# PSUM layout of the scatter windows and the PE/DVE handshake around them in a two-layer GNN kernel

A Trainium2 kernel in raw Bass, reviewed for correctness before it was run.

## The reference

~~~python
import numpy as np
import jax
import jax.numpy as jnp
def _softmax(x, axis=-1):
    return jax.nn.softmax(x, axis=axis)
def _gelu(x):
    return jax.nn.gelu(x, approximate=True)
def _silu(x):
    return jax.nn.silu(x)
def _sigmoid(x):
    return jax.nn.sigmoid(x)
def _layernorm(x, axis=-1, eps=1e-05):
    m = jnp.mean(x, axis=axis, keepdims=True)
    v = jnp.var(x, axis=axis, keepdims=True)
    return (x - m) / jnp.sqrt(v + eps)
def _scatter_add(tgt, idx, src, axis=0):
    return tgt.at[idx].add(src)
def _segment_sum(src, seg, n):
    return jax.ops.segment_sum(src, seg, n)
kernel_name = 'mk_gnn_preln_d2_gnn_r8_002305'
def setup_inputs(seed: int=0):
    np.random.seed(seed)
    _w = jnp.asarray
    def _rec_inputs():
        import jax
        import jax.numpy as jnp
        _gk = jax.random.key(seed)
        x = -0.0005121 + 1.001 * jax.random.normal(jax.random.fold_in(_gk, 1), (12500, 32), jnp.float32)
        src = jax.random.randint(jax.random.fold_in(_gk, 2), (200000,), 0, 12500, jnp.int32)
        dst = jax.random.randint(jax.random.fold_in(_gk, 3), (200000,), 0, 12500, jnp.int32)
        _o = jnp.argsort(dst, stable=True)
        src = src[_o]
        dst = dst[_o]
        edge_attr_32 = 0.000216709 + 1.00012 * jax.random.normal(jax.random.fold_in(_gk, 12), (200000, 32), jnp.float32)
        edge_attr_4 = 0.000714719 + 1.00021 * jax.random.normal(jax.random.fold_in(_gk, 13), (200000, 4), jnp.float32)
        return (x, src, dst, edge_attr_32, edge_attr_4)
    x, src, dst, edge_attr_32, edge_attr_4 = _rec_inputs()
    def _L0_gnn_setup():
        import jax, jax.numpy as jnp
        import numpy as np
        MUL = 8
        N_NODES = 12500
        N_EDGES = 100000
        EDGE_DIM = 32
        MLP_DIM = 64
        W_NUMEL = 4 * MUL * MUL
        ALPHA = 0.25
        C110 = 1.0 / np.sqrt(3.0)
        SI_SCALE = 1.0 / np.sqrt(MUL)
        key = jax.random.key(seed)
        ks = jax.random.split(key, 10)
        node_attr = jax.random.normal(ks[0], (N_NODES, 4 * MUL), dtype=jnp.float32)
        edge_index = jax.random.randint(ks[1], (2, N_EDGES), 0, N_NODES, dtype=jnp.int64)
        edge_sh = jax.random.normal(ks[2], (N_EDGES, 4), dtype=jnp.float32)
        edge_feat = jax.random.normal(ks[3], (N_EDGES, EDGE_DIM), dtype=jnp.float32)
        W1 = jax.random.normal(ks[4], (EDGE_DIM, MLP_DIM), dtype=jnp.float32) / np.sqrt(EDGE_DIM)
        b1 = jnp.zeros((MLP_DIM,), dtype=jnp.float32)
        W2 = jax.random.normal(ks[5], (MLP_DIM, W_NUMEL), dtype=jnp.float32) / np.sqrt(MLP_DIM)
        b2 = jnp.zeros((W_NUMEL,), dtype=jnp.float32)
        si_w0 = jax.random.normal(ks[6], (MUL, MUL), dtype=jnp.float32)
        si_w1 = jax.random.normal(ks[7], (MUL, MUL), dtype=jnp.float32)
        return {'node_attr': node_attr, 'edge_index': edge_index, 'edge_sh': edge_sh, 'edge_feat': edge_feat, 'W1': W1, 'b1': b1, 'W2': W2, 'b2': b2, 'si_w0': si_w0, 'si_w1': si_w1}
    _L0_gnn_all = _L0_gnn_setup()
    _L0_gnn_in = {k: v for k, v in _L0_gnn_all.items() if k in ('W1', 'b1', 'W2', 'b2', 'si_w0', 'si_w1')}
    del _L0_gnn_all
    def _L1_gnn_setup():
        import jax, jax.numpy as jnp
        import numpy as np
        N_NODES = 12500
        N_EDGES = 200000
        D_FEAT = 32
        key = jax.random.key(seed)
        k_feat, k_src, k_dst = jax.random.split(key, 3)
        feat = jax.random.normal(k_feat, (N_NODES, D_FEAT), dtype=jnp.float32)
        eps = jnp.zeros((1,), dtype=jnp.float32)
        edge_src = jax.random.randint(k_src, (N_EDGES,), 0, N_NODES, dtype=jnp.int32)
        edge_dst = jax.random.randint(k_dst, (N_EDGES,), 0, N_NODES, dtype=jnp.int32)
        return {'feat': feat, 'eps': eps, 'edge_src': edge_src, 'edge_dst': edge_dst}
    _L1_gnn_all = _L1_gnn_setup()
    _L1_gnn_in = {k: v for k, v in _L1_gnn_all.items() if k in ('eps',)}
    del _L1_gnn_all
    return {'x': x, 'src': src, 'dst': dst, 'edge_attr_32': edge_attr_32, 'edge_attr_4': edge_attr_4, 'L0_gnn_W1': _L0_gnn_in['W1'], 'L0_gnn_b1': _L0_gnn_in['b1'], 'L0_gnn_W2': _L0_gnn_in['W2'], 'L0_gnn_b2': _L0_gnn_in['b2'], 'L0_gnn_si_w0': _L0_gnn_in['si_w0'], 'L0_gnn_si_w1': _L0_gnn_in['si_w1'], 'L1_gnn_eps': _L1_gnn_in['eps']}
def reference(x, src, dst, edge_attr_32, edge_attr_4, L0_gnn_W1, L0_gnn_b1, L0_gnn_W2, L0_gnn_b2, L0_gnn_si_w0, L0_gnn_si_w1, L1_gnn_eps):
    import jax
    import jax.numpy as jnp
    def _L0_gnn_ref(node_attr, edge_index, edge_sh, edge_feat, W1, b1, W2, b2, si_w0, si_w1):
        import jax, jax.numpy as jnp
        import numpy as np
        MUL = 8
        N_NODES = 12500
        N_EDGES = 100000
        EDGE_DIM = 32
        MLP_DIM = 64
        W_NUMEL = 4 * MUL * MUL
        ALPHA = 0.25
        C110 = 1.0 / np.sqrt(3.0)
        SI_SCALE = 1.0 / np.sqrt(MUL)
        n = node_attr.shape[0]
        e = edge_sh.shape[0]
        h = jax.nn.relu(edge_feat @ W1 + b1)
        w = (h @ W2 + b2).reshape(e, 4, MUL, MUL)
        w_000, w_011, w_101, w_110 = (w[:, 0], w[:, 1], w[:, 2], w[:, 3])
        s = node_attr[:, :MUL]
        v = node_attr[:, MUL:].reshape(n, MUL, 3)
        src, dst = (edge_index[0], edge_index[1])
        s_e = s[src]
        v_e = v[src]
        sh0 = edge_sh[:, 0]
        sh1 = edge_sh[:, 1:4]
        m0 = ALPHA * (jnp.einsum('ei,eio->eo', s_e * sh0[:, None], w_000) + C110 * jnp.einsum('eim,em,eio->eo', v_e, sh1, w_110))
        m1 = ALPHA * (jnp.einsum('ei,em,eio->eom', s_e, sh1, w_011) + jnp.einsum('eim,eio->eom', v_e * sh0[:, None, None], w_101))
        out0 = jax.ops.segment_sum(m0, dst, num_segments=n)
        out1 = jax.ops.segment_sum(m1.reshape(e, MUL * 3), dst, num_segments=n).reshape(n, MUL, 3)
        out0 = out0 + SI_SCALE * (s @ si_w0)
        out1 = out1 + SI_SCALE * jnp.einsum('nim,io->nom', v, si_w1)
        return jnp.concatenate([out0, out1.reshape(n, MUL * 3)], axis=-1)
    def _L1_gnn_ref(feat, eps, edge_src, edge_dst):
        import jax, jax.numpy as jnp
        import numpy as np
        N_NODES = 12500
        N_EDGES = 200000
        D_FEAT = 32
        neigh = jax.ops.segment_sum(feat[edge_src], edge_dst, num_segments=feat.shape[0])
        return (1.0 + eps) * feat + neigh
    edge_index = jnp.stack([src, dst])
    h = jnp.maximum(_layernorm(x, axis=-1), 0.0)
    x = x + _L0_gnn_ref(h, edge_index, edge_attr_4, edge_attr_32, L0_gnn_W1, L0_gnn_b1, L0_gnn_W2, L0_gnn_b2, L0_gnn_si_w0, L0_gnn_si_w1)
    h = jnp.maximum(_layernorm(x, axis=-1), 0.0)
    x = x + _L1_gnn_ref(h, L1_gnn_eps, src, dst)
    return x
_drawn_inputs = setup_inputs
def setup_inputs(seed=0):
    import zlib
    import numpy as np
    out = dict(_drawn_inputs(seed))
    spreads = {'L0_gnn_b1': (0.0, 0.1), 'L0_gnn_b2': (0.0, 0.1)}
    factors = {}
    for name, (base, spread) in spreads.items():
        noise = np.random.default_rng([zlib.crc32(name.encode()), seed]).standard_normal(out[name].shape)
        drawn = base * np.exp(spread * noise) if base else spread * noise
        out[name] = jnp.asarray(drawn.astype(out[name].dtype))
    for name, factor in factors.items():
        out[name] = (out[name] * factor).astype(out[name].dtype)
    return out
~~~

## The kernel before

This version failed with a data race:

~~~text
PsumBankConflict: PSUM bank conflict (core 0): DVE READ(win_ps) and the earlier PE WRITE(win_ps) both use PSUM bank 6, partitions 0-31, and nothing orders them: the earlier instruction is PE instruction #93 and engine DVE is only synchronized with PE instructions through #78. Two engines may not access one 2048-byte PSUM bank within the same 32-partition quadrant at the same time, reads included and whether or not their bytes overlap (here partitions 0-31 on PE and 0-31 on DVE): the bank is one single-ported RAM per partition and the hardware does not arbitrate. On trn2 the NEFF runs to completion and NRT reports TRAINIUM_NC_ERROR_TYPE_PSUM_COLLISION (NRT_EXEC_COMPLETED_WITH_ERR, code 1004), a colliding read can return corrupted data and a colliding Activation or DVE write is mostly dropped; measured for every pairing of a PE write, an Activation read or write and a DVE read or write in one block, clean across quadrants and across banks. Order the two with a semaphore wait, or put them on different banks. (neuron-cc's scheduler fences such pairs, in a pass concourse does not run; Tile serializes the accesses to each PSUM bank.)
Prior Instruction I-887 :  PE Matmult out=[dt.float32@win_ps_set+128:[[256, 32], [1, 128]]] in=[dt.float32@onehot1_set+512:[[1024, 128], [1, 128]], dt.float32@msg1_set+128:[[256, 128], [1, 32]]] start_tensor_calc=False stop_tensor_calc=False tile_size=(128, 32) tile_position=(0, 0) 
[cut]
~~~

~~~python
from contextlib import ExitStack
import numpy as np
import concourse.bass as bass
from concourse import mybir
from concourse.alu_op_type import AluOpType as ALU
F32 = mybir.dt.float32
I32 = mybir.dt.int32
ACT = mybir.ActivationFunctionType
AX = mybir.AxisListType
P = 128
N_NODES, D = 12500, 32
N_EDGES, D_EDGE, D_MLP, MUL = 200000, 32, 64, 8
SLOTS = -(-N_NODES // P)
NODES = SLOTS * P
TILES = 8
GROUP = TILES * P
QUAD = TILES // 2 * P
GROUPS = 2 * -(-N_EDGES // (2 * GROUP))
EDGES = GROUPS * GROUP
PAIRS = GROUPS // 2
WIN = P
W_NUMEL = 4 * MUL * MUL
ALPHA = 0.25
C110 = 1.0 / float(np.sqrt(3.0))
SI_SCALE = 1.0 / float(np.sqrt(MUL))
EPS = 1e-5
CHUNK = 16
CHUNKS = -(-SLOTS // CHUNK)
def build(nc, x, src, dst_groups, dst_tiles, edge_t, sh, w1, b1, w2, b2, si0, si1, eps, out):
    table_1 = nc.dram_tensor("table_1", (NODES, D), F32).ap()
    table_2 = nc.dram_tensor("table_2", (NODES, D), F32).ap()
    group_table = nc.dram_tensor("group_table", (GROUPS * 2,), I32).ap()
    ctx = ExitStack()
    with ctx:
        def sb(name, shape, dt=F32):
            return ctx.enter_context(nc.sbuf_tensor(name, shape, dt))
        def ps(name, shape):
            return ctx.enter_context(nc.psum_tensor(name, shape, F32))
        def sem(name):
            return ctx.enter_context(nc.semaphore(name))
        x_nm = sb("x_nm", [P, SLOTS, D])
        h_nm = sb("h_nm", [P, SLOTS, D])
        scratch = sb("scratch", [P, SLOTS, D])
        stat = sb("stat", [P, 4, SLOTS])
        eps_ln = sb("eps_ln", [P, 1])
        eps_gin = sb("eps_gin", [P, 1])
        one_plus_eps = sb("one_plus_eps", [P, 1])
        iota_i = sb("iota_i", [P, P], I32)
        iota = sb("iota", [P, P])
        identity = sb("identity", [P, P])
        w1_sb = sb("w1_sb", [D_EDGE, D_MLP])
        b1_sb = sb("b1_sb", [D_MLP, 1])
        w2_sb = sb("w2_sb", [D_MLP + 1, W_NUMEL])
        si_sb = sb("si_sb", [P, P])
        h_t = sb("h_t", [P, 2, P])
        dst_g = sb("dst_g", [PAIRS, 2, GROUP], I32)
        lo_hi = sb("lo_hi", [PAIRS, 2, 2])
        base_flag = sb("base_flag", [PAIRS, 2, 2], I32)
        table = sb("table", [P, GROUPS, 2], I32)
        flags = sb("flags", [1, GROUPS])
        ones_row = sb("ones_row", [1, GROUPS])
        far_upto = sb("far_upto", [1, GROUPS])
        past = sb("past", [PAIRS, 2])
        far_rounds = sb("far_rounds", [1, GROUPS], I32)
        dst_i = sb("dst_i", [P, GROUPS * TILES], I32)
        dst_loc = sb("dst_loc", [P, GROUPS * TILES])
        idx = [sb(f"idx{j}", [P, TILES], I32) for j in range(2)]
        z = [sb(f"z{j}", [P, TILES, D]) for j in range(2)]
        sh_sb = [sb(f"sh{j}", [P, TILES, 4]) for j in range(2)]
        edge_sb = [sb(f"edge{j}", [D_EDGE, GROUP]) for j in range(2)]
        hid = [sb(f"hid{q}", [D_MLP + 1, QUAD]) for q in range(2)]
        onehot = [sb(f"onehot{j}", [P, TILES, WIN]) for j in range(2)]
        msg = [sb(f"msg{j}", [P, TILES, D]) for j in range(2)]
        u = sb("u", [P, TILES, 2 * MUL])
        v_sh = sb("v_sh", [P, TILES, MUL, 3])
        prod_a = [sb(f"prod_a{q}", [P, 4, MUL, 2 * MUL]) for q in range(2)]
        prod_bc = [sb(f"prod_bc{q}", [P, 4, 4, MUL, MUL]) for q in range(2)]
        sums = sb("sums", [P, TILES, 4, MUL])
        p_sh = sb("p_sh", [P, TILES, 3, MUL])
        far = sb("far", [P, TILES])
        onehot_far = sb("onehot_far", [P, TILES, WIN])
        rows_of = [slice(k * D, (k + 1) * D) for k in range(2)]
        acc_sb = sb("acc_sb", [2 * D, NODES + WIN])
        acc = [acc_sb[rows_of[k], :] for k in range(2)]
        hid_ps = [ps(f"hid_ps{q}", [P, QUAD]) for q in range(2)]
        w_ps = [ps(f"w_ps{q}", [P, 4, W_NUMEL]) for q in range(2)]
        win_ps = ps("win_ps", [P, 2, WIN])
        far_ps = ps("far_ps", [P, WIN])
        s_x = sem("s_x")
        s_weights = sem("s_weights")
        s_dst = sem("s_dst")
        s_group_out = sem("s_group_out")
        s_group_in = sem("s_group_in")
        s_si = sem("s_si")
        s_iota = sem("s_iota")
        s_iota_f = sem("s_iota_f")
        s_ident = sem("s_ident")
        s_zero = sem("s_zero")
        s_ones = sem("s_ones")
        s_lo_hi = sem("s_lo_hi")
        s_past = sem("s_past")
        s_w2 = sem("s_w2")
        s_inv = sem("s_inv")
        s_flags = sem("s_flags")
        s_eps = sem("s_eps")
        s_base = sem("s_base")
        s_tables = sem("s_tables")
        s_ln = sem("s_ln")
        s_sq = sem("s_sq")
        s_std = sem("s_std")
        s_h = sem("s_h")
        s_table = [sem("s_table1"), sem("s_table2")]
        s_ht = sem("s_ht")
        s_ht_sb = sem("s_ht_sb")
        s_si_mm = sem("s_si_mm")
        s_x1 = sem("s_x1")
        s_nm = [sem("s_nm1"), sem("s_nm2")]
        s_nm_add = [sem("s_nm_add1"), sem("s_nm_add2")]
        s_x3 = sem("s_x3")
        s_out = sem("s_out")
        s_idx = [[sem(f"s_idx{k}{j}") for j in range(2)] for k in range(2)]
        s_z = [[sem(f"s_z{k}{j}") for j in range(2)] for k in range(2)]
        s_sh = [sem(f"s_sh{j}") for j in range(2)]
        s_edge = [sem(f"s_edge{j}") for j in range(2)]
        s_hid_mm = sem("s_hid_mm")
        s_hid = sem("s_hid")
        s_w_mm = sem("s_w_mm")
        s_onehot = [sem(f"s_onehot{k}") for k in range(2)]
        s_vsh = sem("s_vsh")
        s_u = sem("s_u")
        s_prod_bc = sem("s_prod_bc")
        s_prod = sem("s_prod")
        s_sum_bc = sem("s_sum_bc")
        s_sum_a = sem("s_sum_a")
        s_q = sem("s_q")
        s_msg = sem("s_msg")
        s_win = [sem(f"s_win{k}") for k in range(2)]
        s_acc = [sem(f"s_acc{k}") for k in range(2)]
        s_started = sem("s_started")
        s_far_done = sem("s_far_done")
        s_far_dst = [sem(f"s_far_dst{k}") for k in range(2)]
        s_far_onehot = [sem(f"s_far_onehot{k}") for k in range(2)]
        s_far_win = [sem(f"s_far_win{k}") for k in range(2)]
        s_far_acc = [sem(f"s_far_acc{k}") for k in range(2)]
        block = ctx.enter_context(nc.Block())
        @block.sync
        def _(sp):
            sp.dma_start(x_nm[:, :, :], x).then_inc(s_x, 16)
            sp.dma_start(eps_gin[:, :], eps.to_broadcast([P, 1])).then_inc(s_weights, 16)
            sp.dma_start(w1_sb[:, :], w1).then_inc(s_weights, 16)
            sp.dma_start(b1_sb[:, :], b1).then_inc(s_weights, 16)
            sp.dma_start(w2_sb[0:D_MLP, :], w2).then_inc(s_weights, 16)
            sp.dma_start(w2_sb[D_MLP:D_MLP + 1, :], b2).then_inc(s_weights, 16)
            sp.dma_start(dst_g[:, :, :], dst_groups).then_inc(s_dst, 16)
            sp.dma_start(dst_i[:, :], dst_tiles).then_inc(s_dst, 16)
            sp.wait_ge(s_zero, 1)
            for b in range(P // MUL):
                sp.dma_start(si_sb[b * MUL:(b + 1) * MUL, b * MUL:(b + 1) * MUL],
                             si0 if b % 4 == 0 else si1).then_inc(s_si, 16)
            def loads(g, i, j, first):
                if not first:
                    sp.wait_ge(s_z[0][j], 16 * TILES * i)
                sp.dma_start(idx[j][:, :], src[g, :, :]).then_inc(s_idx[0][j], 16)
                if not first:
                    sp.wait_ge(s_hid_mm, 2 * g - 2)
                sp.dma_start(edge_sb[j][:, :], edge_t[g, :, :]).then_inc(s_edge[j], 16)
                if not first:
                    sp.wait_ge(s_msg, g - 1)
                sp.dma_start(sh_sb[j][:, :, :], sh[g, :, :, :]).then_inc(s_sh[j], 16)
            for j in range(2):
                loads(j, 0, j, True)
            sp.wait_ge(s_h, 1)
            sp.dma_start(table_1.rearrange("(p s) d -> p s d", s=SLOTS), h_nm[:, :, :])\
              .then_inc(s_table[0], 16)
            sp.wait_ge(s_base, 2)
            sp.dma_start(group_table.rearrange("(p n) -> p n", n=4),
                         base_flag[:, :, :].rearrange("p a b -> p (a b)")).then_inc(s_group_out, 16)
            sp.wait_ge(s_group_out, 16)
            sp.dma_start(table[:, :, :].rearrange("p a b -> p (a b)"),
                         group_table.partition_broadcast(P)).then_inc(s_group_in, 16)
            with sp.Fori(1, PAIRS) as i:
                for j in range(2):
                    loads(2 * i + j, i, j, False)
            for j in range(2):
                sp.wait_ge(s_z[0][j], 16 * TILES * PAIRS)
                sp.dma_start(idx[j][:, :], src[j, :, :]).then_inc(s_idx[1][j], 16)
            sp.wait_ge(s_h, 2)
            sp.dma_start(table_2.rearrange("(p s) d -> p s d", s=SLOTS), h_nm[:, :, :])\
              .then_inc(s_table[1], 16)
            with sp.Fori(1, PAIRS) as i:
                for j in range(2):
                    sp.wait_ge(s_z[1][j], 16 * TILES * i)
                    sp.dma_start(idx[j][:, :], src[2 * i + j, :, :]).then_inc(s_idx[1][j], 16)
            for c in range(CHUNKS):
                a, b = c * CHUNK, min((c + 1) * CHUNK, SLOTS)
                sp.wait_ge(s_nm_add[1], c + 1)
                sp.dma_start(out[:, a:b, :], x_nm[:, a:b, :]).then_inc(s_out, 16)
            sp.wait_ge(s_out, 16 * CHUNKS)
        @block.gpsimd
        def _(pool):
            pool.iota(iota_i[:, :], pattern=[[1, P]], base=0, channel_multiplier=0).then_inc(s_iota, 1)
            pool.memset(identity[:, :], 0.0).then_inc(s_ident, 1)
            pool.memset(si_sb[:, :], 0.0).then_inc(s_zero, 1)
            pool.wait_ge(s_ident, 1)
            pool.affine_select(out=identity[:, :], in_=identity[:, :], compare_op=ALU.not_equal,
                               fill=1.0, base=0, pattern=[[-1, P]], channel_multiplier=1)\
                .then_inc(s_ident, 1)
            pool.memset(acc_sb[:, :], 0.0).then_inc(s_zero, 1)
            def gather(k, table_dram, i, j):
                pool.wait_ge(s_idx[k][j], 16 * (i + 1))
                pool.sem_inc(s_started, 1)
                for t in range(TILES):
                    pool.indirect_dma_start(
                        out=z[j][:, t, :], out_offset=None, in_=table_dram,
                        in_offset=bass.IndirectOffsetOnAxis(ap=idx[j][:, t:t + 1], axis=0),
                    ).then_inc(s_z[k][j], 16)
            pool.wait_ge(s_table[0], 16)
            for j in range(2):
                gather(0, table_1, 0, j)
            with pool.Fori(1, PAIRS) as i:
                for j in range(2):
                    pool.wait_ge(s_prod, 2 * (2 * i + j) - 2)
                    gather(0, table_1, i, j)
            pool.wait_ge(s_table[1], 16)
            for j in range(2):
                gather(1, table_2, 0, j)
            with pool.Fori(1, PAIRS) as i:
                for j in range(2):
                    pool.wait_ge(s_win[1], 2 * i + j - 1)
                    gather(1, table_2, i, j)
        @block.scalar
        def _(act):
            def norm(k):
                act.wait_ge(s_ln, 3 * k + 2)
                act.activation(scratch[:, :, :], h_nm[:, :, :], ACT.Square).then_inc(s_sq, 1)
                act.wait_ge(s_ln, 3 * k + 3)
                act.wait_ge(s_eps, 1)
                act.activation(stat[:, 2, :], stat[:, 1, :], ACT.Sqrt, bias=eps_ln[:, :],
                               scale=1.0 / D).then_inc(s_std, 1)
            norm(0)
            for n in range(-(-SLOTS // 4)):
                rows = min(4, SLOTS - 4 * n) * D
                act.wait_ge(s_ht, n + 1)
                if n >= 2:
                    act.wait_ge(s_si_mm, n - 1)
                act.activation(h_t[0:rows, n % 2, :], hid_ps[n % 2][0:rows, 0:P], ACT.Copy,
                               scale=SI_SCALE).then_inc(s_ht_sb, 1)
            act.wait_ge(s_weights, 80)
            act.wait_ge(s_ones, 2)
            def hidden(g, first):
                for q in range(2):
                    act.wait_ge(s_hid_mm, 2 * g + q + 1)
                    if not first:
                        act.wait_ge(s_w_mm, 2 * g + q - 1)
                    act.activation(hid[q][0:D_MLP, :], hid_ps[q][0:D_MLP, :], ACT.Relu,
                                   bias=b1_sb[:, :]).then_inc(s_hid, 1)
            hidden(0, True)
            hidden(1, False)
            with act.Fori(1, PAIRS) as i:
                for j in range(2):
                    hidden(2 * i + j, False)
            norm(1)
        @block.tensor
        def _(pe):
            def scatter(k, gg, j, rows):
                flag = pe.value_load(table[0:1, gg, 1:2], min_val=0, max_val=1)
                with pe.If(flag):
                    done = pe.value_load(far_rounds[0:1, bass.ds(gg, 1)], min_val=0, max_val=GROUPS * SLOTS)
                    with pe.Fori(0, SLOTS) as w:
                        pe.wait_ge(s_far_onehot[k], done + w + 1)
                        pe.wait_ge(s_far_acc[k], done + w)
                        for t in range(TILES):
                            mm = pe.matmul(far_ps[rows_of[k], :], rows[:, t, :], onehot_far[:, t, :],
                                           start=(t == 0), stop=(t == TILES - 1))
                        mm.then_inc(s_far_win[k], 1)
                for t in range(TILES):
                    mm = pe.matmul(win_ps[rows_of[k], j, :], rows[:, t, :], onehot[j][:, t, :],
                                   start=(t == 0), stop=(t == TILES - 1))
                mm.then_inc(s_win[k], 1)
            def to_node_major(k):
                for c in range(CHUNKS):
                    if c >= 2:
                        pe.wait_ge(s_nm_add[k], c - 1)
                    nm = w_ps[c % 2][:, 0:2, :].rearrange("p a (s d) -> p (a s) d", d=D)
                    for s in range(c * CHUNK, min((c + 1) * CHUNK, SLOTS)):
                        mm = pe.matmul(nm[:, s % CHUNK, :], acc[k][:, s:NODES:SLOTS],
                                       identity[rows_of[k], rows_of[k]], start=True, stop=True)
                    mm.then_inc(s_nm[k], 1)
            pe.wait_ge(s_ident, 2)
            pe.wait_ge(s_h, 1)
            pe.wait_ge(s_si, 16 * (P // MUL))
            n_fours = -(-SLOTS // 4)
            def self_product(n):
                rows = min(4, SLOTS - 4 * n) * D
                c = n // 4
                nm = w_ps[c % 2][:, 0:2, :].rearrange("p a d -> p (a d)")
                pe.wait_ge(s_ht_sb, n + 1)
                if n % 4 == 0 and c >= 2:
                    pe.wait_ge(s_x1, c - 1)
                pe.matmul(nm[:, (n % 4) * P:(n % 4) * P + rows], h_t[0:rows, n % 2, :],
                          si_sb[0:rows, 0:rows], start=True, stop=True).then_inc(s_si_mm, 1)
            for n in range(n_fours):
                rows = min(4, SLOTS - 4 * n) * D
                if n >= 2:
                    pe.wait_ge(s_ht_sb, n - 1)
                pe.transpose(hid_ps[n % 2][0:rows, 0:P],
                             h_nm[:, 4 * n:4 * n + rows // D, :].rearrange("p s d -> p (s d)"),
                             identity[:, :]).then_inc(s_ht, 1)
                if n >= 1:
                    self_product(n - 1)
            self_product(n_fours - 1)
            pe.wait_ge(s_w2, 3)
            pe.wait_ge(s_weights, 80)
            def weights(g, i, j, first):
                pe.wait_ge(s_edge[j], 16 * (i + 1))
                for q in range(2):
                    if first:
                        pe.wait_ge(s_ht_sb, n_fours)
                    else:
                        pe.wait_ge(s_hid, 2 * g + q - 1)
                    pe.matmul(hid_ps[q][0:D_MLP, :], w1_sb[:, :],
                              edge_sb[j][:, q * QUAD:(q + 1) * QUAD],
                              start=True, stop=True).then_inc(s_hid_mm, 1)
                for q in range(2):
                    pe.wait_ge(s_hid, 2 * g + q + 1)
                    if first:
                        pe.wait_ge(s_x1, CHUNKS)
                    else:
                        pe.wait_ge(s_prod, 2 * g + q - 1)
                    for t in range(4):
                        mm = pe.matmul(w_ps[q][:, t, :], hid[q][:, t * P:(t + 1) * P], w2_sb[:, :],
                                       start=True, stop=True)
                    mm.then_inc(s_w_mm, 1)
            pe.wait_ge(s_tables, 2)
            weights(0, 0, 0, True)
            weights(1, 0, 1, False)
            pe.wait_ge(s_msg, 1)
            scatter(0, 0, 0, msg[0])
            with pe.Fori(1, PAIRS) as i:
                for j in range(2):
                    g = 2 * i + j
                    weights(g, i, j, False)
                    pe.wait_ge(s_msg, g)
                    scatter(0, g - 1, 1 - j, msg[1 - j])
            pe.wait_ge(s_msg, GROUPS)
            scatter(0, GROUPS - 1, 1, msg[1])
            pe.wait_ge(s_acc[0], GROUPS)
            to_node_major(0)
            def neighbours(g, i, j, first):
                pe.wait_ge(s_z[1][j], 16 * TILES * (i + 1))
                pe.wait_ge(s_onehot[1], g + 1)
                if not first:
                    pe.wait_ge(s_acc[1], g - 1)
                scatter(1, g, j, z[j])
            for j in range(2):
                neighbours(j, 0, j, True)
            with pe.Fori(1, PAIRS) as i:
                for j in range(2):
                    neighbours(2 * i + j, i, j, False)
            pe.wait_ge(s_acc[1], GROUPS)
            to_node_major(1)
        @block.vector
        def _(dve):
            def norm(k):
                dve.tensor_reduce(stat[:, 0, :], x_nm[:, :, :], AX.X, ALU.add).then_inc(s_ln, 1)
                dve.wait_ge(s_ln, 3 * k + 1)
                dve.scalar_tensor_tensor(
                    out=h_nm[:, :, :], in0=stat[:, 0, :].unsqueeze(2).broadcast_to([P, SLOTS, D]),
                    scalar=-1.0 / D, in1=x_nm[:, :, :], op0=ALU.mult, op1=ALU.add).then_inc(s_ln, 1)
                dve.wait_ge(s_sq, k + 1)
                dve.tensor_reduce(stat[:, 1, :], scratch[:, :, :], AX.X, ALU.add).then_inc(s_ln, 1)
                dve.wait_ge(s_std, k + 1)
                dve.reciprocal(stat[:, 3, :], stat[:, 2, :]).then_inc(s_inv, 1)
                dve.wait_ge(s_inv, k + 1)
                dve.scalar_tensor_tensor(
                    out=h_nm[:, :, :], in0=h_nm[:, :, :], scalar=0.0,
                    in1=stat[:, 3, :].unsqueeze(2).broadcast_to([P, SLOTS, D]),
                    op0=ALU.max, op1=ALU.mult).then_inc(s_h, 1)
            dve.memset(eps_ln[:, :], EPS).then_inc(s_eps, 1)
            dve.memset(ones_row[:, :], 1.0).then_inc(s_eps, 1)
            for q in range(2):
                dve.memset(hid[q][D_MLP:D_MLP + 1, :], 1.0).then_inc(s_ones, 1)
            dve.wait_ge(s_x, 16)
            norm(0)
            dve.wait_ge(s_dst, 32)
            dve.tensor_reduce(lo_hi[:, :, 0], dst_g[:, :, :], AX.X, ALU.min).then_inc(s_lo_hi, 1)
            dve.tensor_reduce(lo_hi[:, :, 1], dst_g[:, :, :], AX.X, ALU.max).then_inc(s_lo_hi, 1)
            dve.wait_ge(s_lo_hi, 2)
            dve.scalar_tensor_tensor(out=past[:, :], in0=lo_hi[:, :, 1], scalar=float(-WIN),
                                     in1=lo_hi[:, :, 0], op0=ALU.add, op1=ALU.subtract)\
               .then_inc(s_past, 1)
            dve.tensor_copy(base_flag[:, :, 0], lo_hi[:, :, 0]).then_inc(s_base, 1)
            dve.wait_ge(s_past, 1)
            dve.tensor_scalar(base_flag[:, :, 1], past[:, :], 0.0, None, ALU.is_ge).then_inc(s_base, 1)
            dve.wait_ge(s_weights, 80)
            part_a = w2_sb[:, 0:2 * MUL * MUL].rearrange("k (o i) -> k o i", i=2 * MUL)
            dve.tensor_scalar(part_a[:, :, MUL:], part_a[:, :, MUL:], ALPHA * C110, None, ALU.mult)\
               .then_inc(s_w2, 1)
            dve.tensor_scalar(part_a[:, :, 0:MUL], part_a[:, :, 0:MUL], ALPHA, None, ALU.mult)\
               .then_inc(s_w2, 1)
            dve.tensor_scalar(w2_sb[:, 2 * MUL * MUL:], w2_sb[:, 2 * MUL * MUL:], ALPHA, None, ALU.mult)\
               .then_inc(s_w2, 1)
            dve.tensor_scalar(one_plus_eps[:, :], eps_gin[:, :], 1.0, None, ALU.add).then_inc(s_eps, 1)
            dve.wait_ge(s_iota, 1)
            dve.tensor_copy(iota[:, :], iota_i[:, :]).then_inc(s_iota_f, 1)
            dve.wait_ge(s_group_in, 16)
            dve.tensor_tensor(dst_loc[:, :].rearrange("p (g t) -> p g t", t=TILES),
                              dst_i[:, :].rearrange("p (g t) -> p g t", t=TILES),
                              table[:, :, 0:1].broadcast_to([P, GROUPS, TILES]), ALU.subtract)\
               .then_inc(s_tables, 1)
            dve.tensor_scalar(flags[:, :], table[0:1, :, 1], float(SLOTS), None, ALU.mult)\
               .then_inc(s_flags, 1)
            dve.wait_ge(s_flags, 1)
            dve.wait_ge(s_eps, 2)
            dve.tensor_tensor_scan(far_upto[:, :], ones_row[:, :], flags[:, :], 0.0, ALU.mult, ALU.add)\
               .then_inc(s_flags, 1)
            dve.wait_ge(s_flags, 2)
            dve.tensor_tensor(far_rounds[:, :], far_upto[:, :], flags[:, :], ALU.subtract)\
               .then_inc(s_tables, 1)
            for c in range(CHUNKS):
                a, b = c * CHUNK, min((c + 1) * CHUNK, SLOTS)
                dve.wait_ge(s_si_mm, min(4 * (c + 1), -(-SLOTS // 4)))
                nm = w_ps[c % 2][:, 0:2, :].rearrange("p a (s d) -> p (a s) d", d=D)
                dve.tensor_tensor(x_nm[:, a:b, :], x_nm[:, a:b, :], nm[:, 0:b - a, :], ALU.add)\
                   .then_inc(s_x1, 1)
            dve.wait_ge(s_tables, 2)
            dve.wait_ge(s_iota_f, 1)
            dve.wait_ge(s_zero, 2)
            def one_hot(k, g, j):
                dve.tensor_tensor(
                    onehot[j][:, :, :], iota[:, :].unsqueeze(1).broadcast_to([P, TILES, WIN]),
                    dst_loc[:, bass.ds(g * TILES, TILES)].unsqueeze(2).broadcast_to([P, TILES, WIN]),
                    ALU.is_equal).then_inc(s_onehot[k], 1)
            def accumulate(k, gg, j, first):
                if not first:
                    dve.wait_ge(s_acc[k], gg)
                flag = dve.value_load(table[0:1, gg, 1:2], min_val=0, max_val=1)
                with dve.If(flag):
                    done = dve.value_load(far_rounds[0:1, bass.ds(gg, 1)], min_val=0, max_val=GROUPS * SLOTS)
                    at = bass.ds(gg * TILES, TILES)
                    dve.tensor_scalar(far[:, :], dst_loc[:, at], float(WIN), None, ALU.is_ge)\
                       .then_inc(s_far_dst[k], 1)
                    dve.drain()
                    dve.scalar_tensor_tensor(out=far[:, :], in0=dst_i[:, at], scalar=1.0,
                                             in1=far[:, :], op0=ALU.add, op1=ALU.mult)
                    dve.drain()
                    dve.tensor_scalar(far[:, :], far[:, :], -1.0, None, ALU.add)
                    with dve.Fori(0, SLOTS) as w:
                        dve.drain()
                        dve.wait_ge(s_far_win[k], done + w)
                        dve.tensor_tensor(
                            onehot_far[:, :, :], iota[:, :].unsqueeze(1).broadcast_to([P, TILES, WIN]),
                            far[:, :].unsqueeze(2).broadcast_to([P, TILES, WIN]),
                            ALU.is_equal).then_inc(s_far_onehot[k], 1)
                        dve.drain()
                        dve.tensor_scalar(far[:, :], far[:, :], float(-WIN), None, ALU.add)
                        dve.wait_ge(s_far_win[k], done + w + 1)
                        window = acc[k][:, bass.ds(w * WIN, WIN)]
                        dve.tensor_tensor(window, window, far_ps[rows_of[k], :], ALU.add)\
                           .then_inc(s_far_acc[k], 1)
                    dve.wait_ge(s_far_acc[k], done + SLOTS)
                    dve.sem_inc(s_far_done, 1)
                dve.wait_ge(s_win[k], gg + 1)
                base = dve.value_load(table[0:1, gg, 0:1], min_val=0, max_val=NODES - 1)
                window = acc[k][:, bass.ds(base, WIN)]
                dve.tensor_tensor(window, window, win_ps[rows_of[k], j, :], ALU.add).then_inc(s_acc[k], 1)
            def messages(g, i, j, first):
                m, zz, s = msg[j], z[j], sh_sb[j]
                if not isinstance(g, int):
                    dve.wait_ge(s_win[0], g - 1)
                one_hot(0, g, j)
                dve.wait_ge(s_z[0][j], 16 * TILES * (i + 1))
                dve.wait_ge(s_sh[j], 16 * (i + 1))
                if not first:
                    dve.wait_ge(s_u, 2 * g)
                    dve.wait_ge(s_prod, 2 * g)
                dve.tensor_tensor(
                    v_sh[:, :, :, :].rearrange("p t i m -> p t m i"),
                    zz[:, :, MUL:].rearrange("p t (m i) -> p t m i", m=3),
                    s[:, :, 1:4].unsqueeze(3).broadcast_to([P, TILES, 3, MUL]), ALU.mult)\
                   .then_inc(s_vsh, 1)
                dve.tensor_tensor(u[:, :, 0:MUL], zz[:, :, 0:MUL],
                                  s[:, :, 0:1].broadcast_to([P, TILES, MUL]), ALU.mult)\
                   .then_inc(s_u, 1)
                dve.wait_ge(s_vsh, g + 1)
                dve.tensor_reduce(u[:, :, MUL:], v_sh[:, :, :, :], AX.X, ALU.add).then_inc(s_u, 1)
                for q in range(2):
                    ts = slice(4 * q, 4 * q + 4)
                    w = w_ps[q]
                    dve.wait_ge(s_w_mm, 2 * g + q + 1)
                    if not first:
                        dve.wait_ge(s_sum_bc, 2 * g + q - 1)
                    dve.tensor_tensor(
                        prod_bc[q][:, :, 0, :, :],
                        w[:, :, 128:192].rearrange("p t (o i) -> p t o i", i=MUL),
                        zz[:, ts, 0:MUL].unsqueeze(2).broadcast_to([P, 4, MUL, MUL]), ALU.mult)\
                       .then_inc(s_prod_bc, 1)
                    for c in range(3):
                        dve.tensor_tensor(
                            prod_bc[q][:, :, 1 + c, :, :],
                            w[:, :, 192:256].rearrange("p t (o i) -> p t o i", i=MUL),
                            zz[:, ts, MUL * (1 + c):MUL * (2 + c)].unsqueeze(2)
                            .broadcast_to([P, 4, MUL, MUL]), ALU.mult).then_inc(s_prod_bc, 1)
                    dve.wait_ge(s_u, 2 * g + 2)
                    if not first:
                        dve.wait_ge(s_sum_a, 2 * g + q - 1)
                    dve.tensor_tensor(
                        prod_a[q][:, :, :, :],
                        w[:, :, 0:128].rearrange("p t (o i) -> p t o i", i=2 * MUL),
                        u[:, ts, :].unsqueeze(2).broadcast_to([P, 4, MUL, 2 * MUL]), ALU.mult)\
                       .then_inc(s_prod, 1)
                if not first:
                    dve.wait_ge(s_q, 2 * g)
                for q in range(2):
                    ts = slice(4 * q, 4 * q + 4)
                    dve.wait_ge(s_prod_bc, 8 * g + 4 * q + 4)
                    dve.tensor_reduce(sums[:, ts, :, :].rearrange("p t c o -> p (t c o)"),
                                      prod_bc[q][:, :, :, :, :].rearrange("p t c o i -> p (t c o) i"),
                                      AX.X, ALU.add).then_inc(s_sum_bc, 1)
                    dve.wait_ge(s_prod, 2 * g + q + 1)
                    dve.tensor_reduce(m[:, ts, 0:MUL], prod_a[q][:, :, :, :], AX.X, ALU.add)\
                       .then_inc(s_sum_a, 1)
                dve.wait_ge(s_sum_bc, 2 * g + 2)
                dve.tensor_tensor(
                    m[:, :, MUL:].rearrange("p t (m o) -> p t m o", m=3), sums[:, :, 1:4, :],
                    s[:, :, 0:1].unsqueeze(3).broadcast_to([P, TILES, 3, MUL]), ALU.mult)\
                   .then_inc(s_q, 1)
                if not first:
                    dve.wait_ge(s_msg, g)
                dve.tensor_tensor(
                    p_sh[:, :, :, :], sums[:, :, 0:1, :].broadcast_to([P, TILES, 3, MUL]),
                    s[:, :, 1:4].unsqueeze(3).broadcast_to([P, TILES, 3, MUL]), ALU.mult)\
                   .then_inc(s_q, 1)
                dve.wait_ge(s_q, 2 * g + 2)
                dve.wait_ge(s_sum_a, 2 * g + 2)
                dve.tensor_tensor(
                    m[:, :, MUL:], m[:, :, MUL:], p_sh[:, :, :, :].rearrange("p t m o -> p t (m o)"),
                    ALU.add).then_inc(s_msg, 1)
            messages(0, 0, 0, True)
            messages(1, 0, 1, False)
            accumulate(0, 0, 0, True)
            with dve.Fori(1, PAIRS) as i:
                for j in range(2):
                    g = 2 * i + j
                    messages(g, i, j, False)
                    accumulate(0, g - 1, 1 - j, False)
            accumulate(0, GROUPS - 1, 1, False)
            def add_chunks(k):
                for c in range(CHUNKS):
                    a, b = c * CHUNK, min((c + 1) * CHUNK, SLOTS)
                    dve.wait_ge(s_nm[k], c + 1)
                    nm = w_ps[c % 2][:, 0:2, :].rearrange("p a (s d) -> p (a s) d", d=D)
                    dve.tensor_tensor(x_nm[:, a:b, :], x_nm[:, a:b, :], nm[:, 0:b - a, :], ALU.add)\
                       .then_inc(s_nm_add[k], 1)
            add_chunks(0)
            dve.wait_ge(s_nm_add[0], CHUNKS)
            norm(1)
            dve.wait_ge(s_h, 2)
            dve.wait_ge(s_eps, 3)
            dve.scalar_tensor_tensor(out=x_nm[:, :, :], in0=h_nm[:, :, :], scalar=one_plus_eps[:, :],
                                     in1=x_nm[:, :, :], op0=ALU.mult, op1=ALU.add).then_inc(s_x3, 1)
            one_hot(1, 0, 0)
            one_hot(1, 1, 1)
            accumulate(1, 0, 0, True)
            with dve.Fori(1, PAIRS) as i:
                for j in range(2):
                    g = 2 * i + j
                    dve.wait_ge(s_win[1], g - 1)
                    one_hot(1, g, j)
                    accumulate(1, g - 1, 1 - j, False)
            accumulate(1, GROUPS - 1, 1, False)
            dve.wait_ge(s_x3, 1)
            add_chunks(1)
FEATURES = np.concatenate([np.arange(MUL), MUL + np.arange(3 * MUL).reshape(MUL, 3).T.ravel()])
def weight_order():
    cols = np.arange(W_NUMEL).reshape(4, MUL, MUL)
    w_000, w_011, w_101, w_110 = (c.T for c in cols)
    return np.concatenate([np.concatenate([w_000, w_110], axis=1).ravel(), w_011.ravel(), w_101.ravel()])
def kernel(x, src, dst, edge_attr_32, edge_attr_4, L0_gnn_W1, L0_gnn_b1, L0_gnn_W2, L0_gnn_b2,
           L0_gnn_si_w0, L0_gnn_si_w1, L1_gnn_eps):
    import concourse.bacc as bacc
    from concourse.bass_utils import run_bass_kernel_spmd
    def padded(a, n, value=0):
        a = np.asarray(a)
        out = np.full((n,) + a.shape[1:], value, a.dtype)
        out[:a.shape[0]] = a
        return out
    order = weight_order()
    dst_p = padded(dst, EDGES, NODES - 1)
    arrays = {
        "x": padded(x, NODES)[:, FEATURES].reshape(P, SLOTS, D),
        "src": padded(src, EDGES).reshape(GROUPS, P, TILES),
        "dst_groups": dst_p.reshape(PAIRS, 2, GROUP),
        "dst_tiles": dst_p.reshape(GROUPS, P, TILES).transpose(1, 0, 2).reshape(P, GROUPS * TILES),
        "edge_t": padded(edge_attr_32, EDGES).reshape(GROUPS, P, TILES, D_EDGE)
        .transpose(0, 3, 2, 1).reshape(GROUPS, D_EDGE, GROUP),
        "sh": padded(edge_attr_4, EDGES).reshape(GROUPS, P, TILES, 4),
        "w1": np.asarray(L0_gnn_W1),
        "b1": np.asarray(L0_gnn_b1).reshape(D_MLP, 1),
        "w2": np.asarray(L0_gnn_W2)[:, order],
        "b2": np.asarray(L0_gnn_b2)[order].reshape(1, W_NUMEL),
        "si0": np.asarray(L0_gnn_si_w0),
        "si1": np.asarray(L0_gnn_si_w1),
        "eps": np.asarray(L1_gnn_eps).reshape(1, 1),
    }
    nc = bacc.Bacc("TRN2", target_bir_lowering=False, num_devices=1)
    args, ins = [], {}
    for name, a in arrays.items():
        a = np.ascontiguousarray(a)
        ins[f"in_{name}"] = a
        args.append(nc.dram_tensor(f"in_{name}", a.shape, mybir.dt.from_np(a.dtype),
                                   kind="ExternalInput").ap())
    args.append(nc.dram_tensor("out_nodes", (P, SLOTS, D), F32, kind="ExternalOutput").ap())
    build(nc, *args)
    r = run_bass_kernel_spmd(nc, [ins], core_ids=[0])
    got = r.results[0]["out_nodes"].reshape(NODES, D)[:N_NODES]
    back = np.empty(D, np.int64)
    back[FEATURES] = np.arange(D)
    return np.ascontiguousarray(got[:, back])
~~~

## The change

The change declares the regular scatter window and the out-of-window scatter each as a whole 2 KiB PSUM bank. The two-slot window becomes one slot. Before PE overwrites that slot, `scatter` waits until the vector engine has added the previous group's window into `acc`. This wait replaces the looser one in `neighbours` and covers both layers, so PE and DVE should never be in the window's bank together.

~~~diff
--- before.py
+++ after.py
@@ -83,10 +83,10 @@
         acc_sb = sb("acc_sb", [2 * D, NODES + WIN])
         acc = [acc_sb[rows_of[k], :] for k in range(2)]
         hid_ps = [ps(f"hid_ps{q}", [P, QUAD]) for q in range(2)]
         w_ps = [ps(f"w_ps{q}", [P, 4, W_NUMEL]) for q in range(2)]
-        win_ps = ps("win_ps", [P, 2, WIN])
-        far_ps = ps("far_ps", [P, WIN])
+        win_ps = ps("win_ps", [P, 512])[:, 0:WIN]
+        far_ps = ps("far_ps", [P, 512])[:, 0:WIN]
         s_x = sem("s_x")
         s_weights = sem("s_weights")
         s_dst = sem("s_dst")
         s_group_out = sem("s_group_out")
@@ -272,10 +272,11 @@
                         for t in range(TILES):
                             mm = pe.matmul(far_ps[rows_of[k], :], rows[:, t, :], onehot_far[:, t, :],
                                            start=(t == 0), stop=(t == TILES - 1))
                         mm.then_inc(s_far_win[k], 1)
+                pe.wait_ge(s_acc[k], gg)
                 for t in range(TILES):
-                    mm = pe.matmul(win_ps[rows_of[k], j, :], rows[:, t, :], onehot[j][:, t, :],
+                    mm = pe.matmul(win_ps[rows_of[k], :], rows[:, t, :], onehot[j][:, t, :],
                                    start=(t == 0), stop=(t == TILES - 1))
                 mm.then_inc(s_win[k], 1)
             def to_node_major(k):
                 for c in range(CHUNKS):
@@ -345,19 +346,17 @@
             pe.wait_ge(s_msg, GROUPS)
             scatter(0, GROUPS - 1, 1, msg[1])
             pe.wait_ge(s_acc[0], GROUPS)
             to_node_major(0)
-            def neighbours(g, i, j, first):
+            def neighbours(g, i, j):
                 pe.wait_ge(s_z[1][j], 16 * TILES * (i + 1))
                 pe.wait_ge(s_onehot[1], g + 1)
-                if not first:
-                    pe.wait_ge(s_acc[1], g - 1)
                 scatter(1, g, j, z[j])
             for j in range(2):
-                neighbours(j, 0, j, True)
+                neighbours(j, 0, j)
             with pe.Fori(1, PAIRS) as i:
                 for j in range(2):
-                    neighbours(2 * i + j, i, j, False)
+                    neighbours(2 * i + j, i, j)
             pe.wait_ge(s_acc[1], GROUPS)
             to_node_major(1)
         @block.vector
         def _(dve):
@@ -462,9 +461,9 @@
                     dve.sem_inc(s_far_done, 1)
                 dve.wait_ge(s_win[k], gg + 1)
                 base = dve.value_load(table[0:1, gg, 0:1], min_val=0, max_val=NODES - 1)
                 window = acc[k][:, bass.ds(base, WIN)]
-                dve.tensor_tensor(window, window, win_ps[rows_of[k], j, :], ALU.add).then_inc(s_acc[k], 1)
+                dve.tensor_tensor(window, window, win_ps[rows_of[k], :], ALU.add).then_inc(s_acc[k], 1)
             def messages(g, i, j, first):
                 m, zz, s = msg[j], z[j], sh_sb[j]
                 if not isinstance(g, int):
                     dve.wait_ge(s_win[0], g - 1)
~~~

## The check

The check is the build for the chip, then a run in the instruction-level simulator with its race detector on. The run must end, and the outputs must be finite and agree with the reference within bounds. The ways it can end:

A. it passes
B. a data race: two accesses to the same memory (SBUF, PSUM or DRAM) that nothing orders, a PSUM bank conflict among them
C. a semaphore race: a wait that different increments can meet, or an increment or clear that is not ordered with a wait and can change what the wait sees
D. deadlock or hang: instructions wait on each other for ever, whether the build finds the cycle, the simulator stops, or the run times out
E. NaN or inf turns up in an output or on the way
F. wrong values: finite, but they differ from the reference by more than the check allows
G. a read of memory that was never written or still holds another tile's data, or an access out of bounds
H. the build refuses the kernel: no space, an operand or instruction that the hardware rules do not allow, or a check of the builder such as low-precision accumulation
I. the chip stops the program with an error

## The review, before the run

**PSUM space.** `hid_ps` takes 2 banks and `w_ps` takes 2×2 (4×256 fp32 = 4 KiB each). `win_ps` and `far_ps` at `[P, 512]` take one each. That is exactly 8 banks. The old report put `win_ps` in bank 6, so it stays there and `far_ps` fills bank 7. The `[:, 0:WIN]` slices are APs, indexed again as `win_ps[rows_of[k], :]`, just as `acc[k]` already is. The output is 32 partitions × 128 columns at partition 0 or 32, which is legal.

**Window bank.** For group gg, PE writes after `pe.wait_ge(s_acc[k], gg)`. That count is reached by the DVE add that read group gg-1. DVE reads gg after `dve.wait_ge(s_win[k], gg + 1)`, raised by the last of the eight matmuls. Both directions are ordered. At gg=0 the wait is for 0 and passes at once. Layer 1 starts after PE has waited for `s_acc[0]` = 196.

**Deadlock from the tighter wait (least trusted place).**
- Layer 0: PE runs weights(g), waits `s_msg` ≥ g, then scatter(g-1) waits `s_acc[0]` ≥ g-1. DVE runs messages(g-1), accumulate(g-2), messages(g), accumulate(g-1).
- accumulate(g-2) needs only scatter(g-2), already issued, and messages(g-1) needs weights(g-1) and scatter(g-3), issued before that. No cycle.
- Tail: scatter(195) needs `s_acc` ≥ 195, given by accumulate(194) in the last trip (g=195).
- Layer 1: neighbours(1) waits `s_acc[1]` ≥ 1. DVE issues both first one-hots before accumulate(1,0), which needs only scatter(1,0). Later, one_hot(g) waits `s_win[1]` ≥ g-1, the scatter of g-2 that last read that buffer.

**The removed wait.** `s_acc[1]` ≥ g-1 is implied by ≥ g. It now sits after the far branch, but that branch uses its own bank, `onehot_far` and the `s_far_*` counters.

**Far branch.** A 1024-edge group of sorted destinations covers about 64 nodes. Group 195 runs from about 12480 to the padding node 12543, a span near 63. Flags should be 0 and the branch is not taken.

**Steady-state reuse.** The old failure came around groups 0 and 1, so the rest needs its own check.
- `w_ps[q]`: PE waits `s_prod` ≥ 2g+q-1, the last read of (g-1,q). The two q buffers are in different banks.
- `hid_ps[q]` and `hid[q]`: `s_hid` and `s_w_mm` ≥ 2g+q-1. Safe.
- `edge_sb` waits `s_hid_mm` ≥ 2g-2, `sh_sb` waits `s_msg` ≥ g-1, `z` waits `s_prod` ≥ 2g-2 or `s_win[1]` ≥ g-1. Each names group g-2.
- `onehot[j]` and `msg[j]`: `s_win[0]` ≥ g-1. Safe.
- DVE temporaries (`u`, `prod_*`, `sums`, `p_sh`, `acc`) have explicit same-engine waits.
- `to_node_major` alternates `w_ps` buffers and waits `s_nm_add` ≥ c-1. Its start follows `s_acc` = 196, after every earlier DVE use of `w_ps`.
- DMA semaphores: waits ask for full totals (128(i+1) per gather set), and the next set cannot start until the consumer has passed its wait. The largest count is 12544.

**Second norm.** `s_ln` reaches 4, 5 and 6 as waited, and `s_h` reaches 2 before `table_2` is stored. `h_nm` is free by then, because its earlier store preceded every gather.

**Bounds.** base ≤ 12543, so base+128 fits `NODES + WIN` = 12672. The slice `s:NODES:SLOTS` gives 128 columns for every s < 98.

**Values.** `FEATURES` makes vectors m-major. `weight_order` matches the [o, i] products. ALPHA and C110 are folded into `w2_sb` including the bias row. Column s + 98p of `acc` matches node p·98+s. Padded edges add zero in layer 0 and reach only discarded node 12543 in layer 1. Padded rows normalise to 0. `acc_sb` is zeroed and the window is fully written, so no NaN source appears.

**Start flags.** Each window group opens with `start=(t == 0)`, and no second accumulation group is open in its bank. The several start=True matmuls per `w_ps` bank are single-shot, so clearing written-bits is harmless.

A 0.87, B 0.04, C 0.02, D 0.02, E 0.005, F 0.025, G 0.005, H 0.01, I 0.005.

Forecast: A.

## The result

The version passed the check.

## Why

**The collision that the earlier run shows.** The old `win_ps = ps("win_ps", [P, 2, WIN])` took 2 × 128 × 4 = 1024 bytes per partition, so both slots lay in one 2 KiB bank. Bank 6 in the report is that bank.

The reported write can be counted out, numbering only transposes and matmuls from 1. There are 25 transposes and 25 self products, which makes 50. Then `weights(0, ...)` and `weights(1, ...)` add 10 each, reaching 70, and `scatter(0, 0, 0, msg[0])` adds eight, ending at #78. In the first loop trip (i=1, j=0), `weights(2, ...)` ends at #88 and the scatter of group 1 starts at #89.

So #93 is its matmul t=4. That agrees with `msg1_set+128` (4 × 32) and `onehot1_set+512` (4 × 128). DVE was synchronized only through #78, so nothing ordered its read of group 0's slot against PE's write of group 1's. Separate bytes did not help.

**What orders the bank now.** PE runs `pe.wait_ge(s_acc[k], gg)` before the first window matmul. The gg-th increment comes from the DVE add that read group gg-1. In the other direction, DVE waits `dve.wait_ge(s_win[k], gg + 1)`, and only the last of the eight matmuls increments that semaphore. Each bound is exact:
- With `gg - 1` on the PE side, the write of group gg and the read of group gg-1 would be unordered. With a single slot the data itself could also be overwritten.
- With `gg + 1`, PE would wait for the add of group gg, which itself waits for that scatter. Neither could proceed.

These two variants are not run.

**Why layer 0 needed the wait inside `scatter`.** Before the change, layer 0 reached the scatter of group g-1 through `pe.wait_ge(s_msg, g)`. In DVE order `messages(g-1)` stands before `accumulate(g-2)`, so that wait says nothing about the add of g-2. The old `neighbours` wait covered layer 1 only, and its count `g - 1` suited two slots. Had it stayed the only wait, layer 0 would have kept the reported fault with the single slot.

**Why the tighter wait does not deadlock.** In a loop trip PE issues `weights(g)`, waits for `s_msg`, then runs the scatter of g-1, which waits for `accumulate(g-2)`. In DVE order that add stands after `messages(g-1)` and before `messages(g)`. From PE it needs only the scatter of g-2, which PE issued one group earlier. `messages(g)` needs `weights(g)`, which PE issues before the waiting scatter. In layer 1 both first one-hots stand before the first accumulate, and later ones wait only for `s_win[1]` ≥ g-1.

**Space.** `hid_ps` takes 2 banks, `w_ps` takes 4, and `win_ps` and `far_ps` take one each: 8 of 8. Two whole banks for the window and one for `far_ps` would need 9. The single slot with a strict wait fits.

**What is not settled.** The pass shows the whole version holds under this check, but no run isolates the new wait from the single slot. With sorted destinations of about 16 edges per node, a 1024-edge group spans about 64 nodes, below `WIN`, so the far branch should be skipped. The matmul count above fits groups 0 and 1 skipping it in the earlier run. No printed run confirms it for the other groups, and its handshake may never have been exercised. Whether the old `far_ps` shared bank 6 with `win_ps` is not shown either.

## On a chip

The Trainium skill's PSUM page describes the bank × quadrant collision on trn2 hardware as an error plus corrupted data, and the waits in the code order both directions of access to the window's bank. No chip run is shown, and the far-scatter branch, which the inputs probably never enter, would be as untested there as here.

## The review in hindsight

The forecast of A was right. The deciding step was to state both directions for the one remaining slot: PE writes group gg after `pe.wait_ge(s_acc[k], gg)`, and DVE reads it after `dve.wait_ge(s_win[k], gg + 1)`. It then treated the stricter wait as a possible deadlock and placed `accumulate(g-2)` and `weights(g)` in each engine's order, which closes the main risk that such a fix adds.

It also went past the reported bank to the buffers reused in later trips, since the earlier run had stopped near the start of the loop. Its remark that the old failure "came around groups 0 and 1" was stated without a count. Counting the matmuls up to #78 and #93 confirms it.

The far branch was dismissed by estimating the node span of a sorted group. That is sound reasoning for forecasting this check, but it is no verification of the branch.

## What to carry to other kernels

When two engines alternate on PSUM slots, check which bank each slot occupies: two slots in one 2 KiB bank allow no safe overlap between engines on the same 32-partition quadrant, as the earlier run's conflict shows. When such a double buffer becomes a single slot, a wait before each write must cover the last read of the immediately preceding use, on every path that writes the slot, including a path that had no explicit wait before. Then walk both engines' program order once more, because the tightened wait must name work that the other engine can finish without anything the waiter issues after that wait.
